# A change to a kernel

A Trainium2 kernel in raw Bass. Each change is traced through the code before it is run; then its result is given, and at the end why.

## The inputs

From the reference program:

~~~python
kernel_name = 'mk_adj_resnorm_d1_adj_r2_4e70a7'
_drawn_inputs = setup_inputs
def setup_inputs(seed: int=0):
    np.random.seed(seed)
    _w = jnp.asarray
    def _rec_inputs():
        import jax
        import jax.numpy as jnp
        _gk = jax.random.key(seed)
        x = -9.806e-05 + 1 * jax.random.normal(jax.random.fold_in(_gk, 1), (8192, 128), jnp.float32)
        _a = jax.random.bernoulli(jax.random.fold_in(_gk, 2), 0.00195312, (8192, 8192))
        _a = jnp.logical_or(_a, jnp.eye(8192, dtype=bool))
        _af = _a.astype(jnp.float32)
        _af = _af * jax.random.uniform(jax.random.fold_in(_gk, 3), (8192, 8192), jnp.float32, 0.05, 1)
        adj = _af
        return (x, adj)
    x, adj = _rec_inputs()
    def _L0_gnn_setup():
        import jax, jax.numpy as jnp
        import numpy as np
        def _lap_mul(A, x):
            d = 1.0 / jnp.sqrt(jnp.sum(A, axis=-1))
            return d[:, None] * (A @ (d[:, None] * x))
        key = jax.random.key(seed)
        k1, k2, k3, k4, k5, k6 = jax.random.split(key, 6)
        N, D_IN, D_OUT = (2048, 128, 128)
        x = jax.random.normal(k1, (N, D_IN), dtype=jnp.float32)
        A = jax.random.uniform(k2, (N, N), dtype=jnp.float32)
        s1 = 1.0 / np.sqrt(D_IN)
        W1 = jax.random.uniform(k3, (D_IN, D_OUT), minval=-s1, maxval=s1, dtype=jnp.float32)
        b1 = jax.random.uniform(k4, (D_OUT,), minval=-s1, maxval=s1, dtype=jnp.float32)
        W2 = jax.random.uniform(k5, (D_IN, D_OUT), minval=-s1, maxval=s1, dtype=jnp.float32)
        b2 = jax.random.uniform(k6, (D_OUT,), minval=-s1, maxval=s1, dtype=jnp.float32)
        return {'x': x, 'A': A, 'W1': W1, 'b1': b1, 'W2': W2, 'b2': b2, 'sigma': 1, 'k': 4}
    _L0_gnn_all = _L0_gnn_setup()
    _L0_gnn_in = {k: v for k, v in _L0_gnn_all.items() if k in ('W1', 'b1', 'W2', 'b2')}
    del _L0_gnn_all
    return {'x': x, 'adj': adj, 'L0_gnn_W1': _L0_gnn_in['W1'], 'L0_gnn_b1': _L0_gnn_in['b1'], 'L0_gnn_W2': _L0_gnn_in['W2'], 'L0_gnn_b2': _L0_gnn_in['b2']}
def setup_inputs(seed=0):
    import zlib
    import numpy as np
    out = dict(_drawn_inputs(seed))
    spreads = {}
    factors = {}
    for name, (base, spread) in spreads.items():
        noise = np.random.default_rng([zlib.crc32(name.encode()), seed]).standard_normal(out[name].shape)
        drawn = base * np.exp(spread * noise) if base else spread * noise
        out[name] = jnp.asarray(drawn.astype(out[name].dtype))
    for name, factor in factors.items():
        out[name] = (out[name] * factor).astype(out[name].dtype)
    return out
~~~

## The kernel

This version passes the check below. Parts that the changes do not touch are left out, as marked.

~~~python
from contextlib import ExitStack
import concourse.bass as bass
from concourse import mybir
F32 = mybir.dt.float32
F32R = mybir.dt.float32r
BF16 = mybir.dt.bfloat16
U32 = mybir.dt.uint32
I32 = mybir.dt.int32
ALU = mybir.AluOpType
ACT = mybir.ActivationFunctionType
AX_X = mybir.AxisListType.X
P = 128
BLK = 512
TPB = BLK // P
GT = 8
KNN = 4
TOP = 8
KEEP = 3
BANKS1 = 6
LAG = 2
EPS_D2 = 1e-10
EPS_LN = 1e-5
ds = bass.ds
def gnn_resnorm(nc, x, xT, adjb, W1, b1, W2, b2, out):
    N, D = x.shape
    NT = N // P
    NB = N // BLK
    NG = NT // GT
    BPG = GT // TPB
    IBS = NB // GT
    QW = 2048
    NQ = N // QW
    HW = 2 * BLK
    NH = N // HW
    NC = NQ * TOP
# ... lines 36 to 42 stand in the diff
        return [(r + KEEP + 1 + k) % NB for k in range(NB)]
    kept_slots = [STREAM + sum(e + 1 for e in range(1, d)) for d in range(1, KEEP + 2)]
    SLOTS1 = kept_slots[KEEP]
    def slot1(r, k):
        if k < PER_ROW:
            use, slot = divmod(r * PER_ROW + k, STREAM)
        else:
            d = k - PER_ROW + 1
            use, at = divmod(r, d + 1)
# ... lines 52 to 68 left out
    for r, jb in pass1:
# ... lines 70 to 78 left out
    with whole:
# ... lines 80 to 82 left out
        def sem(name):
            return whole.enter_context(nc.semaphore(name))
        def psum(name, shape):
            return whole.enter_context(nc.psum_tensor(name, shape, F32))
        sb = maker(whole)
        aggT = sb("aggT", [P, N])
        y1 = sb("y1", [P, NT * D])
        w1 = sb("w1", [P, D])
        w2 = sb("w2", [P, D])
        b1b = sb("b1b", [P, D])
        ident = sb("ident", [P, P])
        ones = sb("ones", [P, P])
        half = sb("half", [P, GT * KNN])
        neghalf = sb("neghalf", [P, GT])
        iota_c = sb("iota_c", [P, NC])
        quarter_at = sb("quarter_at", [P, NC])
        rs_all = sb("rs_all", [P, NT])
        d1_all = sb("d1_all", [P, NT])
        d2_all = sb("d2_all", [P, NT])
        sq_all = sb("sq_all", [P, NT])
        s_all = sb("s_all", [P, NT * KNN])
        nb_all = sb("nb_all", [P, NT * KNN], U32)
# ... lines 105 to 114 stand in the diff
        agg_zeroed = sem("agg_zeroed")
        loaded = [sem(f"loaded{k}") for k in range(SLOTS1)]
        rows_added = sem("rows_added")
# ... lines 118 to 126 left out
        p2_rows = sem("p2_rows")
        usum_ready = sem("usum_ready")
        z_ready = sem("z_ready")
        zstep = sem("zstep")
        z_done = sem("z_done")
# ... lines 132 to 139 stand in the diff
        gram_free = sem("gram_free")
        gram_ready = sem("gram_ready")
        quarter_ready = sem("quarter_ready")
        quarter_keyed = sem("quarter_keyed")
        quarter_free = sem("quarter_free")
        knn_step = sem("knn_step")
        grp_step = sem("grp_step")
        v_ready = sem("v_ready")
# ... lines 148 to 153 stand in the diff
        xg_loaded = sem("xg_loaded")
        xtg_loaded = sem("xtg_loaded")
        psx_ready = sem("psx_ready")
        yw_done = sem("yw_done")
        yw_stored = sem("yw_stored")
        a_loaded = [sem(f"a_loaded{k}") for k in range(IBS * BPG)]
        block_used = sem("block_used")
        prod_ready = sem("prod_ready")
        prod_free = sem("prod_free")
# ... lines 163 to 167 left out
        ofin_ready = sem("ofin_ready")
        fin_ready = sem("fin_ready")
        fin_step = sem("fin_step")
# ... lines 171 to 180 left out
        acc = s1("acc", [P, WB])
        scope.close()
        right = ExitStack()
# ... lines 184 to 202 stand in the diff
        xw_g = s3("xw_g", [P, GT * D])
        stat_h = s3("stat_h", [P, 2, P], F32R)
        stat_l = s3("stat_l", [P, 2, P], F32R)
        cand = s3("cand", [P, 2, NC])
        cand_at = s3("cand_at", [P, GT, NC], U32)
        cand_f = cand_at[:].bitcast(F32)
        pick = s3("pick", [P, GT, NC])
        topv = s3("topv", [P, GT, TOP])
        top_at = s3("top_at", [P, GT, TOP], U32)
        top_f = s3("top_f", [P, GT, KNN])
        nb_f = s3("nb_f", [P, GT, KNN])
# ... lines 214 to 220 stand in the diff
        right.close()
        right = ExitStack()
        sr = maker(right)
        gsum = y1
        rows4 = sr("rows4", [P, 2, 4 * KNN, D], F32, "right")
        idx_c = sr("idx_c", [P, 2, 4 * KNN], U32, "right")
        s_c = sr("s_c", [P, 2, 4 * KNN], F32, "right")
        ofin = sr("ofin", [P, 2, IBS, BLK], F32, "right")
        xb = sr("xb", [P, 2, GT, D], F32, "right")
        res = sr("res", [P, GT, D], F32, "right")
# ... lines 231 to 238 left out
        a_tail = sr("a_tail", [P, IBS * BPG, WB], F32, "right")
# ... lines 240 to 242 left out
        def apart(eng):
            eng.sem_inc(wait_carrier, 1)
# ... lines 245 to 249 left out
        def _(sp):
# ... lines 251 to 259 left out
            for r in range(NB):
                for k, jb in enumerate(columns(r)):
# ... lines 262 to 264 left out
                    sp.dma_start(ring1[:, slot, :], adjb[r, jb]).then_inc(loaded[slot], 16)
                    if r == 0 and k == 0:
                        sp.dma_start(y1[:].rearrange("p (t f) -> p t f", f=D), x_t).then_inc(consts_loaded, 16)
            for m, (ib, jb) in enumerate(pass2):
                if m < R2:
                    slot_free(m, uses1(m))
                else:
                    was_ib, was_jb = pass2[m - R2]
                    if was_jb == NB - 1:
                        sp.wait_ge(p2_rows, was_ib + 1)
                    else:
                        sp.wait_ge(p2_blocks, m - R2 + 1 - was_ib)
                sp.dma_start(ring2[:, m % R2, :], adjb[ib, jb]).then_inc(loaded[m % R2], 16)
            def load_a(g, q, ring, slots):
                s = g * GT + q
                for i in range(IBS * BPG):
                    c, b = divmod(i, BPG)
                    if slots[i] == i and len(set(slots)) == 3:
                        if i == 0:
                            sp.wait_ge(prod_ready, s * IBS + IBS)
                    elif slots[i] != i:
                        sp.wait_ge(block_used, s * IBS + 1)
                    elif b == 0:
                        sp.wait_ge(block_used, s * IBS + c - 1)
                    else:
                        sp.wait_ge(prod_ready, s * IBS + c + 1)
                    sp.dma_start(ring[:, slots[i], :], adjb[q * IBS + c, g * BPG + b]).then_inc(a_loaded[i], 16)
            sp.wait_ge(p2_rows, LONE)
# ... lines 293 to 296 left out
            sp.wait_ge(gram_ready, NH * NT)
            sp.wait_ge(quarter_keyed, NQ * NT)
# ... lines 299 to 302 left out
        def _(pool):
            n = [0]
            def made(ins):
                n[0] += 1
                ins.then_inc(pool_consts, 1)
# ... lines 308 to 320 left out
            with pool.Fori(0, NB) as ib:
                pool.wait_ge(rs_ready, ib + 1)
                pool.tensor_tensor(d1_c[:], rs_c[:], neghalf[:, 0:TPB], ALU.pow).then_inc(d1_ready, 1)
            pool.wait_ge(usum_ready, NB)
            pool.memset(aggT[:], 0.0).then_inc(agg_zeroed, 1)
            def add_squares(t):
                for q in range(NQ):
                    pool.wait_ge(quarter_ready, t * NQ + q + 2)
                    pool.tensor_tensor(keys[:, q, :], keys[:, q, :], sqb[:, q * QW:(q + 1) * QW], ALU.add
                                       ).then_inc(quarter_keyed, 1)
            def store_table(g):
# ... lines 332 to 374 stand in the diff
            pool.wait_ge(yw_stored, 16 * NG)
            with pool.Fori(0, (NT // 4) // 2) as half_s:
                s = half_s * 2
                for par in range(2):
                    pool.wait_ge(gsum_done, s + par + 1)
                    pool.tensor_copy(idx_c[:, par, :], nb_all[:, ds((s + par) * (4 * KNN), 4 * KNN)]
# ... lines 381 to 388 left out
        @block.scalar
        def _(act):
            for count in (gram_free, quarter_ready, ycur_ready):
# ... lines 392 to 398 stand in the diff
                act.activation(rs_c[:], ps_rs[:, 0:TPB], ACT.Copy).then_inc(rs_ready, 1)
                act.activation(rs_all[:, ds(ib * TPB, TPB)], ps_rs[:, 0:TPB], ACT.Copy)
                act.wait_ge(d1_ready, ib + 1)
                for k in range(TPB):
                    ys = y1[:, ds(ib * WB // TPB + k * D, D)]
                    act.activation(ys, ys, ACT.Copy, scale=d1_c[:, k:k + 1])
                act.activation(d1_all[:, ds(ib * TPB, TPB)], d1_c[:], ACT.Copy).then_inc(y1_ready, 1)
            with act.Fori(0, KEEP + 1) as ib:
                row1(ib)
            with act.Fori(0, LONE // BANKS1) as six:
                for k in range(BANKS1):
                    saved = six * BANKS1 + k
                    act.wait_ge(p1_rows, saved + 1)
                    act.activation(aggT[:, ds(saved * BLK, BLK)], banks1[k], ACT.Copy).then_inc(agg_saved, 1)
# ... lines 413 to 425 stand in the diff
                ins.then_inc(stat_ready, 1)
            def scores(t, par, last=False):
                for h in range(NH):
                    act.wait_ge(gram_ready, t * NH + h + 1)
                    q = h // 2
                    if h % 2 == 0:
                        act.wait_ge(quarter_free, t * NQ + q + 1)
                    ins = act.activation(keys[:, q, (h % 2) * HW:(h % 2 + 1) * HW],
                                         gb[:, 2 * (h % 2):2 * (h % 2) + 2, :].rearrange("p a b -> p (a b)"),
                                         ACT.Copy)
                    ins.then_inc(gram_free, 1) if h % 2 == 0 else ins.then_inc(quarter_ready, 1)
                    if h == 0 and not last:
                        stationary(t + 1, 1 - par)
            def load_group(g):
                if not isinstance(g, int) or g > 0:
                    act.wait_ge(yw_stored, 16 * g)
                act.dma_start(xw_g[:], xT[:, ds(g * (GT * P), GT * P)]).then_inc(xtg_loaded, 16)
            def load_x(g):
                act.dma_start(ystage[:], x_t[:, ds(g * GT, GT), :]).then_inc(xg_loaded, 16)
            def exp_group(g):
                act.wait_ge(r_ready, g + 1)
                if not isinstance(g, int) or g > 0:
                    act.wait_ge(ystage_ready, g)
                act.activation(s_g[:].rearrange("p a b -> p (a b)"), r_g[:].rearrange("p a b -> p (a b)"),
                               ACT.Exp, scale=-0.5).then_inc(s_ready, 1)
            def next_rows(g, more=True):
                act.wait_ge(ystage_ready, g + 1)
                act.wait_ge(prod_ready, (g * GT + 1) * IBS)
                act.activation(ycur[:], ystage[:].rearrange("p t f -> p (t f)"), ACT.Copy).then_inc(ycur_ready, 1)
                act.wait_ge(ycur_ready, g + 2)
                if more:
                    load_x(g + 1)
            def group(g, product, first=False, last=False):
                if product:
# ... lines 460 to 468 stand in the diff
                with act.Fori(0, pairs // 2) as half_k:
                    k = half_k * 2
                    scores(g * GT + 2 + k, 0)
                    scores(g * GT + 3 + k, 1)
                if last:
# ... lines 474 to 484 stand in the diff
            with act.Fori(LAG, NG - 1) as g:
# ... lines 486 to 493 stand in the diff
            act.wait_ge(gram_ready, NH * NT)
            act.wait_ge(pool_consts, CONSTS + 1)
            def finish(q, par, more):
# ... lines 497 to 499 left out
                act.dma_start(out_t[:, ds(q * GT, GT), :], y_out[:, par]).then_inc(y_stored[par], 16)
# ... lines 501 to 505 left out
            with act.Fori(0, (GT - 2) // 2) as half_q:
                q = half_q * 2
# ... lines 508 to 512 left out
                act.wait_ge(y_stored[par], 16 * (GT // 2 + 1))
        @block.tensor
        def _(pe):
# ... lines 516 to 522 stand in the diff
                    pe.wait_ge(rows_added, (NB - 1) * (r + 1))
                    if r >= 1:
                        pe.wait_ge(y1_ready, r)
                    for it in range(TPB):
                        for jt in range(TPB):
                            mm = pe.matmul(ps_rs[:, it:it + 1], acc[:, jt * BLK + it * P:jt * BLK + (it + 1) * P],
                                           ones[:, 0:1], start=(jt == 0), stop=(jt == TPB - 1))
                    mm.then_inc(rowsum_ready, 1)
                    continue
                slot, use = slot1(r, columns(r).index(jb))
# ... lines 533 to 535 left out
                if jb >= r:
                    pe.wait_ge(y1_ready, jb + 1)
                for jt in range(TPB):
                    mm = pe.matmul(banks1[r % BANKS1], y1[:, (jb * TPB + jt) * D:(jb * TPB + jt + 1) * D],
# ... lines 540 to 542 left out
                mm.then_inc(p1_rows if done1[r, jb][0] else p1_blocks, 1)
            def z_product(r):
# ... lines 545 to 547 left out
                for it in range(TPB):
                    mm = pe.matmul(ps_z[:, it * D:(it + 1) * D], usum[:, it * P:(it + 1) * P], w1[:],
                                   start=True, stop=True)
                mm.then_inc(z_ready, 1)
            def z_transpose(r):
                pe.wait_ge(z_done, r + 1)
                if r >= 1:
                    pe.wait_ge(zl_done, r)
# ... lines 556 to 569 stand in the diff
                if first and ib >= 1:
# ... lines 571 to 577 stand in the diff
                for z_step, v in z_after.get((ib, jb), ()):
# ... lines 579 to 601 stand in the diff
                        pe.matmul(bank, stat_h[:, par, :], zTh[:, cols], start=True, stop=False)
# ... lines 603 to 675 stand in the diff
            dve.sem_inc(yw_done, 1)
            for r in range(NB):
                before, _ = slot1(r, 0)
                for k in range(1, NB):
# ... lines 680 to 687 left out
                    dve.tensor_tensor(acc[:], ring1[:, before, :] if k == 1 else acc[:], ring1[:, slot, :],
                                      ALU.add).then_inc(rows_added, 1)
            dve.wait_ge(p1_rows, NB)
            dve.wait_ge(consts_loaded, 4 * 16)
            def finish_z(v, ib):
                at = 7 * v
                dve.tensor_copy(d1_z[:], d1_all[:, ds(ib * TPB, TPB)]).then_inc(zstep, 1)
# ... lines 695 to 697 left out
                for it in range(TPB):
                    dve.scalar_tensor_tensor(out=z_c[:, it, :], in0=ps_z[:, it * D:(it + 1) * D],
                                             scalar=d1_z[:, it:it + 1], in1=b1b[:], op0=ALU.mult,
                                             op1=ALU.add).then_inc(zstep, 1)
# ... lines 702 to 706 left out
                for it in range(TPB):
                    ins = dve.tensor_tensor_reduce(out=junk[:, it, :], in0=z_c[:, it, :], in1=z_c[:, it, :],
                                                   scale=1.0, scalar=0.0, op0=ALU.mult, op1=ALU.add,
                                                   accum_out=sq_c[:, it:it + 1])
                ins.then_inc(zstep, 1)
                dve.wait_ge(zstep, at + 7)
                dve.tensor_copy(sq_all[:, ds(ib * TPB, TPB)], sq_c[:]).then_inc(z_done, 1)
                dve.wait_ge(zh_done, v + 1)
                cols = ds(ib * BLK, BLK)
                dve.tensor_tensor(zTl[:, cols], ps_zt, zTh[:, cols].bitcast(F32),
                                  ALU.subtract).then_inc(zl_done, 1)
            for ib in range(LONE, NB):
                v = ib - LONE
                dve.wait_ge(z_ready, v + 1)
                dve.tensor_copy(usum[:], banks1[ib % BANKS1]).then_inc(usum_ready, 1)
                finish_z(v, ib)
            dve.wait_ge(agg_saved, LONE)
            with dve.Fori(0, LONE // 2) as half_two:
                for par in range(2):
# ... lines 726 to 747 stand in the diff
                    dve.wait_ge(quarter_keyed, (g * GT + k) * NQ + q + 1)
                    c8 = cand[:, k % 2, q * TOP:(q + 1) * TOP]
                    apart(dve)
# ... lines 751 to 753 left out
                    dve.max_index(cand_at[:, k, q * TOP:(q + 1) * TOP], c8, keys[:, q, :]
                                  ).then_inc(quarter_free, 1)
                dve.max(topv[:, k, :], cand[:, k % 2, :]).then_inc(knn_step, 1)
# ... lines 757 to 767 stand in the diff
                    dve.wait_ge(r_ready, g)
                dve.wait_ge(knn_step, (g * GT + GT) * (NQ + 1))
                sq = sq_all[:, ds(g * GT, GT)].unsqueeze(2).to_broadcast([P, GT, KNN])
                dve.scalar_tensor_tensor(out=v_g[:], in0=topv[:, :, 0:KNN], scalar=-2.0, in1=sq,
                                         op0=ALU.mult, op1=ALU.add).then_inc(grp_step, 1)
                dve.wait_ge(grp_step, at + 1)
                dve.tensor_scalar(v_g[:], v_g[:], 0.0, EPS_D2, ALU.max, ALU.add).then_inc(v_ready, 1)
# ... lines 775 to 777 left out
                dve.tensor_tensor(cand_f, cand_f, quarter_at[:].unsqueeze(1).to_broadcast([P, GT, NC]),
                                  ALU.add).then_inc(grp_step, 1)
                dve.wait_ge(grp_step, at + 4)
                for k in range(KNN):
# ... lines 782 to 787 left out
                    dve.tensor_tensor(pick[:], pick[:], cand_f, ALU.mult).then_inc(grp_step, 1)
                    dve.wait_ge(grp_step, at + 6 + 3 * k)
                    dve.tensor_reduce(nb_f[:, :, k], pick[:], AX_X, ALU.add).then_inc(grp_step, 1)
# ... lines 791 to 820 stand in the diff
                dve.tensor_copy(s_c[:, par, :], s_all[:, ds(s * (4 * KNN), 4 * KNN)]).then_inc(scal_ready, 1)
                dve.wait_ge(scal_ready, s + 1)
                dve.wait_ge(gathered[par], (s - par) * (4 * KNN * 8) + 16 * 4 * KNN)
                for k in range(KNN):
                    if k:
                        dve.wait_ge(gs_step, s * 3 + k)
                    for i in range(4):
                        to = gsum[:, ds(s * (4 * D) + i * D, D)]
                        j = i * KNN + k
                        if k == 0:
                            ins = dve.tensor_scalar(to, rows4[:, par, j, :], s_c[:, par, j:j + 1], None, ALU.mult)
                        else:
                            ins = dve.scalar_tensor_tensor(out=to, in0=rows4[:, par, j, :],
# ... lines 834 to 860 stand in the diff
                dve.wait_ge(gsum_done, 2 * q + 4)
                if not isinstance(q, int) or q > 0:
# ... lines 863 to 869 stand in the diff
                    dve.wait_ge(b2_loaded, 16)
# ... lines 871 to 877 stand in the diff
                                                   in1=xb[:, par, i, :], op0=ALU.mult, op1=ALU.add)
                ins.then_inc(norm_step, 1)
                dve.wait_ge(norm_step, at + 3)
                for i in range(GT):
                    ins = dve.bn_stats(stats[:, i, :], res[:, i, :])
                ins.then_inc(norm_step, 1)
                dve.wait_ge(norm_step, at + 4)
                apart(dve)
                for i in range(GT):
                    ins = dve.bn_aggr(mv[:, i, :], stats[:, i, :])
                ins.then_inc(var_ready, 1)
# ... lines 889 to 892 left out
                for i in range(GT):
                    ins = dve.tensor_scalar(y_out[:, par, i, :], res[:, i, :], mv[:, i, 0:1], rstd[:, i:i + 1],
                                            ALU.subtract, ALU.mult)
                ins.then_inc(y_ready, 1)
# ... lines 897 to 929 left out
~~~

## The check

Each version is built for the chip and then run in the instruction-level simulator with its race detector on. The run must end, and the outputs must be finite and agree with the reference within bounds. A version can fail by a data race, a semaphore race, a deadlock, NaN or inf, wrong values, a read of memory that it has not written, or a refusal by the build. The simulator fills memory that was never written with NaN and refuses most reads of bytes that still belong to an earlier tile. The race detector takes semaphore waits and drains, with what follows from them, as order. Queue order serves between TensorE's matmuls and transposes, except in the row-tile case below; on another engine it does not order a compute instruction's write after an earlier compute instruction's read, whatever the distance. It also counts as data races, when nothing orders them, two engines on one PSUM bank and 32-partition quadrant, reads included; two matmuls from different row tiles of one tiling mode into one bank and quadrant; and two Pool instructions in which different Q7 cores both read or both write the same 16 partitions, the cores being counted from each operand's start partition. A wait on an engine's compute instruction covers its earlier compute instructions. Most reads of SBUF or PSUM bytes last written under another tensor's name are refused, padding included.

## Change 1, to the kernel above

~~~diff
--- before.py
+++ after.py
@@ -36,7 +36,7 @@
     STREAM = 7
     PER_ROW = NB - KEEP
     LONE = NB - 1 - KEEP
-    R2 = 6
+    R2 = 4
     WB = TPB * BLK
     assert D == P and IBS == 2 and NB == 16 and NG > LAG + 1 and LONE % BANKS1 == 0
     def columns(r):
@@ -105,10 +105,10 @@
         rs_c = sb("rs_c", [P, TPB])
         d1_c = sb("d1_c", [P, TPB])
         gb = psum("gb", [P, 4, BLK])
-        pp = psum("pp", [P, 2, BLK])
-        px = psum("px", [P, 2, BLK])
+        pp = psum("pp", [P, 2, IBS, BLK])
+        px = pp[:, 1]
         ps_rs, ps_z, ps_zt = (gb[:, k, :] for k in range(3))
-        banks1 = [px[:, 0, :], px[:, 1, :], gb[:, 3, :], pp[:, 1, :], gb[:, 1, :], gb[:, 2, :]]
+        banks1 = [px[:, 0, :], px[:, 1, :], gb[:, 3, :], pp[:, 0, 1, :], gb[:, 1, :], gb[:, 2, :]]
         consts_loaded = sem("consts_loaded")
         pool_consts = sem("pool_consts")
         wait_carrier = sem("wait_carrier")
@@ -132,8 +132,7 @@
         zt_ready = sem("zt_ready")
         zh_done = sem("zh_done")
         zl_done = sem("zl_done")
-        sq_step = sem("sq_step")
-        diag_ready = sem("diag_ready")
+        zsq_ready = sem("zsq_ready")
         sqb_ready = sem("sqb_ready")
         sqb_done = sem("sqb_done")
         stat_ready = sem("stat_ready")
@@ -148,6 +147,7 @@
         r_ready = sem("r_ready")
         s_ready = sem("s_ready")
         pool_step = sem("pool_step")
+        d2_ready = sem("d2_ready")
         ystage_ready = sem("ystage_ready")
         ycur_ready = sem("ycur_ready")
         nb_ready = sem("nb_ready")
@@ -184,19 +184,20 @@
         sr = maker(right)
         zTh = sr("zTh", [P, N], F32R, "right")
         zTl = sr("zTl", [P, N], F32R, "right")
+        sqb = sr("sqb", [P, N], F32, "right")
         scope = ExitStack()
         s2 = maker(scope)
         ring2 = s2("ring2", [P, R2, WB])
         usum = s2("usum", [P, BLK])
         z_c = s2("z_c", [P, TPB, D])
         junk = s2("junk", [P, TPB, D])
+        zsq = s2("zsq", [P, BLK])
         d1_z = s2("d1_z", [P, TPB])
         sq_c = s2("sq_c", [P, TPB])
         scope.close()
         scope = ExitStack()
         s3 = maker(scope)
         keys = y1[:, :].rearrange("p (s w) -> p s w", w=QW)
-        sqb = sr("sqb", [P, N], F32, "right")
         a_ring = s3("a_ring", [P, 3, WB])
         ycur = s3("ycur", [P, GT * D])
         ystage = s3("ystage", [P, GT, D])
@@ -214,7 +215,6 @@
         v_g = s3("v_g", [P, GT, KNN])
         r_g = s3("r_g", [P, GT, KNN])
         s_g = s3("s_g", [P, GT, KNN])
-        sq_c4 = s3("sq_c4", [P, 2, TPB])
         sum_a = s3("sum_a", [P, GT])
         sum_b = s3("sum_b", [P, GT])
         d2_g = s3("d2_g", [P, GT])
@@ -332,43 +332,51 @@
                 pool.wait_ge(yw_done, g + 2)
                 pool.dma_start(yw_t[:, ds(g * GT, GT), :], xw_g[:].rearrange("p (t f) -> p t f", f=D)
                                ).then_inc(yw_stored, 16)
-            def weights(g):
+            def distance_root(g):
                 pool.wait_ge(v_ready, g + 1)
                 pool.tensor_tensor(r_g[:].rearrange("p a b -> p (a b)"), v_g[:].rearrange("p a b -> p (a b)"),
                                    half[:], ALU.pow).then_inc(r_ready, 1)
+            def row_weights(g):
                 pool.wait_ge(s_ready, g + 1)
                 pool.tensor_copy(s_all[:, ds(g * (GT * KNN), GT * KNN)], s_g[:].rearrange("p a b -> p (a b)"))
                 pool.tensor_tensor(sum_a[:], s_g[:, :, 0], s_g[:, :, 1], ALU.add).then_inc(pool_step, 1)
                 pool.tensor_tensor(sum_b[:], s_g[:, :, 2], s_g[:, :, 3], ALU.add).then_inc(pool_step, 1)
-                pool.wait_ge(pool_step, 5 * g + 2)
+                pool.wait_ge(pool_step, 4 * g + 2)
                 pool.tensor_tensor(sum_a[:], sum_a[:], sum_b[:], ALU.add).then_inc(pool_step, 1)
-                pool.wait_ge(pool_step, 5 * g + 3)
+                pool.wait_ge(pool_step, 4 * g + 3)
                 pool.tensor_tensor(sum_b[:], sum_a[:], rs_all[:, ds(g * GT, GT)], ALU.add).then_inc(pool_step, 1)
-                pool.wait_ge(pool_step, 5 * g + 4)
+                pool.wait_ge(pool_step, 4 * g + 4)
                 pool.wait_ge(yw_done, g + 1)
-                pool.tensor_tensor(d2_g[:], sum_b[:], neghalf[:], ALU.pow).then_inc(pool_step, 1)
-                pool.wait_ge(pool_step, 5 * g + 5)
+                pool.tensor_tensor(d2_g[:], sum_b[:], neghalf[:], ALU.pow).then_inc(d2_ready, 1)
+            def scaled_rows(g):
+                pool.wait_ge(d2_ready, g + 1)
                 pool.tensor_copy(d2_all[:, ds(g * GT, GT)], d2_g[:])
                 pool.wait_ge(xg_loaded, 16 * (g + 1))
                 pool.tensor_tensor(ystage[:], ystage[:], d2_g[:].unsqueeze(2).to_broadcast([P, GT, D]),
                                    ALU.mult).then_inc(ystage_ready, 1)
-            def group(g, first=False, second=False):
+            def group(g, first=False):
                 add_squares(g * GT)
                 add_squares(g * GT + 1)
                 if not first:
-                    if not second:
-                        store_table(g - 2)
-                    weights(g - 1)
-                with pool.Fori(2, GT) as k:
+                    distance_root(g - 1)
+                add_squares(g * GT + 2)
+                if not first:
+                    row_weights(g - 1)
+                add_squares(g * GT + 3)
+                if not first:
+                    scaled_rows(g - 1)
+                with pool.Fori(4, GT) as k:
                     add_squares(g * GT + k)
-            pool.wait_ge(sqb_done, NB + 2)
+                if not first:
+                    store_table(g - 1)
+            pool.wait_ge(sqb_done, NB)
             group(0, first=True)
-            group(1, second=True)
-            with pool.Fori(2, NG) as g:
+            with pool.Fori(1, NG) as g:
                 group(g)
-            store_table(NG - 2)
-            weights(NG - 1)
+            distance_root(NG - 1)
+            row_weights(NG - 1)
             store_table(NG - 1)
+            scaled_rows(NG - 1)
             pool.wait_ge(gram_ready, NH * NT)
             pool.memset(eps_c[:], EPS_LN).then_inc(pool_consts, 1)
             pool.wait_ge(nb_ready, NG)
@@ -392,7 +400,6 @@
                 act.sem_inc(count, 1)
             for count in y_stored:
                 act.sem_inc(count, 16)
-            act.sem_inc(sqb_done, 2)
             act.wait_ge(consts_loaded, 4 * 16)
             def row1(ib):
                 act.wait_ge(rowsum_ready, ib + 1)
@@ -413,13 +420,18 @@
                     row1(saved + (KEEP + 1))
             act.wait_ge(rowsum_ready, NB)
             act.wait_ge(p1_rows, NB)
-            def high_part(v, ib):
+            def high_part(v, ib, par):
                 act.wait_ge(zt_ready, v + 2)
+                act.activation(zsq[:], ps_zt, ACT.Square).then_inc(zsq_ready, 1)
                 act.activation(zTh[:, ds(ib * BLK, BLK)], ps_zt, ACT.Copy).then_inc(zh_done, 1)
-            with act.Fori(0, NB - LONE) as v:
-                high_part(v, v + LONE)
-            with act.Fori(0, LONE) as ib:
-                high_part(ib + (NB - LONE), ib)
+                act.wait_ge(sqb_ready, v + 1)
+                act.activation(sqb[:, ds(ib * BLK, BLK)], px[:, par, :], ACT.Copy, scale=-0.5).then_inc(sqb_done, 1)
+            with act.Fori(0, (NB - LONE) // 2) as half_v:
+                for par in range(2):
+                    high_part(half_v * 2 + par, half_v * 2 + (LONE + par), par)
+            with act.Fori(0, LONE // 2) as half_b:
+                for par in range(2):
+                    high_part(half_b * 2 + (NB - LONE + par), half_b * 2 + par, par)
             def stationary(t, par):
                 for dst, src in ((stat_h, zTh), (stat_l, zTl)):
                     ins = act.activation(dst[:, par, :], src[:, ds(t * P, P)].bitcast(F32), ACT.Copy)
@@ -460,9 +472,7 @@
                     next_rows(g - LAG)
                 scores(g * GT, 0)
                 scores(g * GT + 1, 1)
-                if first:
-                    load_x(0)
-                else:
+                if not first:
                     exp_group(g - 1)
                     load_group(g - 1)
                 pairs = GT - 2 if not last else GT - 4
@@ -474,11 +484,8 @@
                     scores(g * GT + GT - 2, 0)
                     scores(g * GT + GT - 1, 1, last=True)
             act.wait_ge(zl_done, NB)
-            with act.Fori(0, NB // 2) as half_b:
-                for par in range(2):
-                    b = half_b * 2 + par
-                    act.wait_ge(sqb_ready, b + 3)
-                    act.activation(sqb[:, ds(b * BLK, BLK)], px[:, par, :], ACT.Copy).then_inc(sqb_done, 1)
+            act.wait_ge(p2_rows, LONE)
+            load_x(0)
             stationary(0, 0)
             group(0, False, first=True)
             group(1, False)
@@ -486,8 +493,8 @@
                 group(g, True)
             group(NG - 1, True, last=True)
             next_rows(NG - 2)
+            load_group(NG - 1)
             exp_group(NG - 1)
-            load_group(NG - 1)
             next_rows(NG - 1, more=False)
             def norm_load(q, par):
                 act.dma_start(xb[:, par], x_t[:, ds(q * GT, GT), :]).then_inc(xb_loaded[par], 16)
@@ -516,7 +523,6 @@
             pe.wait_ge(pool_consts, CONSTS)
             for count in (z_ready, zt_ready):
                 pe.sem_inc(count, 1)
-            pe.sem_inc(sqb_ready, 2)
             begun = set()
             for r, jb in pass1:
                 if jb is None:
@@ -556,14 +562,22 @@
                 for it in range(TPB):
                     mm = pe.transpose(ps_zt[:, it * P:(it + 1) * P], z_c[:, it, :], ident[:])
                 mm.then_inc(zt_ready, 1)
+            def z_squares(r):
+                pe.wait_ge(zsq_ready, r + 1)
+                if r >= 2:
+                    pe.wait_ge(sqb_done, r - 1)
+                mm = pe.matmul(px[:, r % 2, :], ones[:], zsq[:], start=True, stop=True)
+                mm.then_inc(sqb_ready, 1)
             FULL = NB - LONE
             z_after = {}
             for v in range(FULL):
                 z_after.setdefault((0, KEEP + 1 + 3 * v), []).append((z_product, v))
-                z_after.setdefault((0, KEEP + 3 + 3 * v), []).append((z_transpose, v))
+                z_after.setdefault((0, KEEP + 2 + 3 * v), []).append((z_transpose, v))
+                z_after.setdefault((0, KEEP + 3 + 3 * v), []).append((z_squares, v))
             for ib in range(1, LONE):
                 z_after.setdefault((ib, ib + KEEP + 1), []).append((z_product, FULL + ib - 1))
-                z_after.setdefault((ib, min(ib + KEEP + 3, NB - 1)), []).append((z_transpose, FULL + ib - 1))
+                z_after.setdefault((ib, min(ib + KEEP + 2, NB - 1)), []).append((z_transpose, FULL + ib - 1))
+                z_after.setdefault((ib, min(ib + KEEP + 3, NB - 1)), []).append((z_squares, FULL + ib - 1))
             pe.wait_ge(agg_saved, LONE)
             for m, (ib, jb) in enumerate(pass2):
                 first = jb == ib + KEEP + 1
@@ -571,7 +585,7 @@
                     pe.wait_ge(usum_ready, FULL + ib - 1)
                 pe.wait_ge(loaded[m % R2], 16 * (uses1(m % R2) + m // R2 + 1))
                 for jt in range(TPB):
-                    mm = pe.matmul(pp[:, ib % 2, :], y1[:, (jb * TPB + jt) * D:(jb * TPB + jt + 1) * D],
+                    mm = pe.matmul(pp[:, 0, ib % 2, :], y1[:, (jb * TPB + jt) * D:(jb * TPB + jt + 1) * D],
                                    ring2[:, m % R2, jt * BLK:(jt + 1) * BLK],
                                    start=(first and jt == 0), stop=(jb == NB - 1 and jt == TPB - 1))
                 mm.then_inc(p2_rows if jb == NB - 1 else p2_blocks, 1)
@@ -579,23 +593,15 @@
                     z_step(v)
             z_product(NB - 1)
             z_transpose(NB - 1)
-            with pe.Fori(0, NB // 2) as half_b:
-                for par in range(2):
-                    b = half_b * 2 + par
-                    pe.wait_ge(diag_ready, b + 1)
-                    pe.wait_ge(sqb_done, b + 1)
-                    mm = pe.matmul(px[:, par, :], ones[:], ystage[:, par * TPB:(par + 1) * TPB, :].rearrange(
-                        "p a b -> p (a b)"), start=True, stop=True)
-                    mm.then_inc(sqb_ready, 1)
+            z_squares(NB - 1)
             pe.wait_ge(zl_done, NB)
             pe.sem_inc(prod_ready, IBS)
-            def scores(t, par):
-                pe.wait_ge(stat_ready, t + 1)
-                for h in range(NH):
+            def score_quarter(t, par, q):
+                for h in range(2 * q, 2 * q + 2):
                     if h % 2 == 0:
-                        pe.wait_ge(gram_free, t * NQ + h // 2 + 1)
+                        pe.wait_ge(gram_free, t * NQ + q + 1)
                     else:
-                        pe.wait_ge(quarter_ready, t * NQ + h // 2 + 1)
+                        pe.wait_ge(quarter_ready, t * NQ + q + 1)
                     for c in range(2):
                         bank = gb[:, 2 * (h % 2) + c, :]
                         cols = slice((2 * h + c) * BLK, (2 * h + c + 1) * BLK)
@@ -603,73 +609,80 @@
                         pe.matmul(bank, stat_h[:, par, :], zTl[:, cols], start=False, stop=False)
                         mm = pe.matmul(bank, stat_l[:, par, :], zTh[:, cols], start=False, stop=True)
                     mm.then_inc(gram_ready, 1)
-            def product(s, c, tail=False, last=False):
-                if last:
-                    pe.wait_ge(ofin_ready, (s - (NG - 1) * GT - 1) * IBS + c + 1)
-                else:
-                    pe.wait_ge(prod_free, s * IBS + c + 1)
-                for b in range(BPG):
-                    i = c * BPG + b
-                    a = (a_tail if tail else a_ring)[:, i if tail else i % 3, :]
-                    pe.wait_ge(a_loaded[i], (s + 1) * 16)
-                    for jt in range(TPB):
-                        k = b * TPB + jt
-                        mm = pe.matmul(pp[:, c, :], ycur[:, k * D:(k + 1) * D], a[:, jt * BLK:(jt + 1) * BLK],
-                                       start=(k == 0), stop=(k == GT - 1))
-                    mm.then_inc(prod_ready if b == BPG - 1 else block_used, 1)
-            def x_w2(g):
+            def a_block(s, par, i, tail=False, last=False):
+                c, b = divmod(i, BPG)
+                if b == 0:
+                    if last:
+                        pe.wait_ge(ofin_ready, (s - (NG - 1) * GT - 2) * IBS + c + 1)
+                    else:
+                        pe.wait_ge(prod_free, s * IBS + c + 1)
+                a = (a_tail if tail else a_ring)[:, i if tail else i % 3, :]
+                pe.wait_ge(a_loaded[i], (s + 1) * 16)
+                for jt in range(TPB):
+                    k = b * TPB + jt
+                    mm = pe.matmul(pp[:, par, c, :], ycur[:, k * D:(k + 1) * D], a[:, jt * BLK:(jt + 1) * BLK],
+                                   start=(k == 0), stop=(k == GT - 1))
+                mm.then_inc(prod_ready if b == BPG - 1 else block_used, 1)
+            def x_w2(g, banks):
                 pe.wait_ge(xtg_loaded, 16 * (g + 1))
-                pe.wait_ge(yw_done, g + 1)
                 for k in range(GT):
-                    mm = pe.matmul(px[:, k // TPB, (k % TPB) * D:(k % TPB + 1) * D], xw_g[:, k * P:(k + 1) * P],
+                    mm = pe.matmul(banks[:, k // TPB, (k % TPB) * D:(k % TPB + 1) * D], xw_g[:, k * P:(k + 1) * P],
                                    w2[:], start=True, stop=True)
                 mm.then_inc(psx_ready, 1)
+            def tile(g, k, par, product):
+                pe.wait_ge(stat_ready, g * GT + k + 1)
+                for q in range(NQ):
+                    score_quarter(g * GT + k, par, q)
+                    if product:
+                        a_block((g - LAG) * GT + k, par, q)
+            def group(g, product, first=False):
+                if product:
+                    pe.wait_ge(ycur_ready, g - LAG + 2)
+                with pe.Fori(0, GT // 2 - 1) as half_k:
+                    for par in range(2):
+                        tile(g, half_k * 2 + par, par, product)
+                tile(g, GT - 2, 0, product)
+                if not first:
+                    if product:
+                        pe.wait_ge(prod_free, ((g - LAG) * GT + GT - 2) * IBS + IBS)
+                    x_w2(g - 1, px)
+                    if product:
+                        pe.wait_ge(yw_done, g + 1)
+                tile(g, GT - 1, 1, product)
+            assert IBS * BPG == NQ
+            group(0, False, first=True)
+            group(1, False)
+            with pe.Fori(LAG, NG) as g:
+                group(g, True)
+            pe.wait_ge(quarter_ready, NQ * NT + 1)
+            pe.wait_ge(gram_free, NQ * NT + 1)
+            x_w2(NG - 1, gb[:, 2:4, :])
+            def tail_step(s, par, last=False):
+                for i in range(IBS * BPG):
+                    a_block(s, par, i, tail=True, last=last)
+            pe.wait_ge(ycur_ready, NG - LAG + 2)
             with pe.Fori(0, GT // 2) as half_k:
-                k = half_k * 2
-                scores(k, 0)
-                scores(k + 1, 1)
-            with pe.Fori(0, GT // 2) as half_k:
-                k = half_k * 2
-                scores(k + GT, 0)
-                scores(k + GT + 1, 1)
-            x_w2(0)
-            with pe.Fori(LAG, NG) as g:
-                with pe.Fori(0, GT // 2) as half_k:
-                    k = half_k * 2
-                    for par in range(2):
-                        scores(g * GT + k + par, par)
-                        pe.wait_ge(ycur_ready, g - LAG + 2)
-                        for c in range(IBS):
-                            product((g - LAG) * GT + k + par, c)
-                x_w2(g - 1)
-            pe.wait_ge(ycur_ready, NG - LAG + 2)
-            for c in range(IBS):
-                product((NG - LAG) * GT, c, tail=True)
-            x_w2(NG - 1)
-            with pe.Fori(1, GT) as k:
-                for c in range(IBS):
-                    product((NG - LAG) * GT + k, c, tail=True)
+                for par in range(2):
+                    tail_step(half_k * 2 + ((NG - LAG) * GT + par), par)
             def last_product(q, par):
                 pe.wait_ge(ofin_ready, IBS * (q + 1))
                 pe.wait_ge(fin_step, q + 1)
                 for c in range(IBS):
                     for it in range(TPB):
-                        mm = pe.matmul(px[:, c, it * D:(it + 1) * D], ofin[:, par, c, it * P:(it + 1) * P],
-                                       w2[:], start=True, stop=True)
+                        mm = pe.matmul(gb[:, 2 * par + c, it * D:(it + 1) * D],
+                                       ofin[:, par, c, it * P:(it + 1) * P], w2[:], start=True, stop=True)
                 mm.then_inc(fin_ready, 1)
-            end = (NG - 1) * GT
+            def last_step(q, par, last):
+                for i in range(IBS * BPG):
+                    if i == BPG and (last or par):
+                        last_product(q - 1, 1 - par)
+                    a_block(q + (NG - 1) * GT, par, i, tail=True, last=last)
             pe.wait_ge(ycur_ready, NG + 1)
-            product(end, 0, True)
-            product(end, 1, True)
-            product(end + 1, 0, True, True)
-            last_product(0, 0)
-            product(end + 1, 1, True, True)
+            last_step(0, 0, False)
+            last_step(1, 1, False)
             with pe.Fori(1, GT // 2) as half_q:
-                q = half_q * 2
                 for par in range(2):
-                    product(q + end + par, 0, True, True)
-                    last_product(q + par - 1, 1 - par)
-                    product(q + end + par, 1, True, True)
+                    last_step(half_q * 2 + par, par, True)
             last_product(GT - 1, 1)
         @block.vector
         def _(dve):
@@ -726,22 +739,11 @@
                     ib = half_two * 2 + par
                     dve.wait_ge(p2_rows, ib + 1)
                     dve.wait_ge(z_ready, ib + (NB - LONE + 1))
-                    dve.tensor_tensor(usum[:], pp[:, par, :], aggT[:, ds(ib * BLK, BLK)],
+                    dve.tensor_tensor(usum[:], pp[:, 0, par, :], aggT[:, ds(ib * BLK, BLK)],
                                       ALU.add).then_inc(usum_ready, 1)
                     finish_z(ib + (NB - LONE), ib)
-            dve.wait_ge(p2_rows, LONE)
-            with dve.Fori(0, NB // 2) as half_b:
-                for par in range(2):
-                    b = half_b * 2 + par
-                    dve.wait_ge(sqb_ready, b + 1)
-                    dve.tensor_copy(sq_c4[:, par, :], sq_all[:, ds(b * TPB, TPB)]).then_inc(sq_step, 1)
-                    dve.wait_ge(sq_step, b + 1)
-                    for k in range(TPB):
-                        ins = dve.tensor_scalar(ystage[:, par * TPB + k, :], ident[:], sq_c4[:, par, k:k + 1],
-                                                -0.5, ALU.mult, ALU.mult)
-                    ins.then_inc(diag_ready, 1)
             dve.sem_inc(quarter_free, NQ)
-            dve.sem_inc(prod_free, IBS)
+            dve.sem_inc(prod_free, 2 * IBS)
             def neighbours(g, k):
                 at = (g * GT + k) * (NQ + 1)
                 for q in range(NQ):
@@ -757,11 +759,11 @@
                 dve.wait_ge(knn_step, at + NQ + 1)
                 apart(dve)
                 dve.max_index(top_at[:, k, :], topv[:, k, :], cand[:, k % 2, :])
-            def add_product(s, q, c):
+            def add_product(s, q, c, par):
                 dve.wait_ge(prod_ready, s * IBS + c + 1 + IBS)
                 cols = q * IBS * BLK + c * BLK
                 cols = ds(cols, BLK) if not isinstance(cols, int) else slice(cols, cols + BLK)
-                dve.tensor_tensor(aggT[:, cols], aggT[:, cols], pp[:, c, :], ALU.add).then_inc(prod_free, 1)
+                dve.tensor_tensor(aggT[:, cols], aggT[:, cols], pp[:, par, c, :], ALU.add).then_inc(prod_free, 1)
             def distances(g):
                 at = g * 16
                 if not isinstance(g, int) or g > 0:
@@ -791,30 +793,30 @@
                 dve.wait_ge(grp_step, at + 16)
                 dve.tensor_copy(nb_all[:, ds(g * (GT * KNN), GT * KNN)], nb_f[:].rearrange("p a b -> p (a b)")
                                 ).then_inc(nb_ready, 1)
-            def table_rows(g):
+            def table_rows(g, banks):
                 dve.wait_ge(psx_ready, g + 1)
-                dve.wait_ge(ystage_ready, g + 1)
+                dve.wait_ge(d2_ready, g + 1)
                 for c in range(2):
                     ins = dve.tensor_tensor(
                         xw_g[:, c * BLK:(c + 1) * BLK].rearrange("p (t f) -> p t f", f=D),
-                        px[:, c, :].rearrange("p (t f) -> p t f", f=D),
+                        banks[:, c, :].rearrange("p (t f) -> p t f", f=D),
                         d2_g[:, c * TPB:(c + 1) * TPB].unsqueeze(2).to_broadcast([P, TPB, D]), ALU.mult)
                 ins.then_inc(yw_done, 1)
-            def group(g, product):
+            def group(g, product, first=False):
                 for k in range(GT):
                     neighbours(g, k)
                     if product:
                         for c in range(IBS):
-                            add_product((g - LAG) * GT + k, k, c)
+                            add_product((g - LAG) * GT + k, k, c, k % 2)
+                    if k == GT - 2 and not first:
+                        table_rows(g - 1, px)
                 distances(g)
             dve.wait_ge(pool_consts, CONSTS)
-            group(0, False)
+            group(0, False, first=True)
+            dve.wait_ge(agg_zeroed, 1)
             group(1, False)
-            table_rows(0)
-            dve.wait_ge(agg_zeroed, 1)
             with dve.Fori(LAG, NG) as g:
                 group(g, True)
-                table_rows(g - 1)
             dve.wait_ge(gram_ready, NH * NT)
             dve.sem_inc(gsum_done, 2)
             def sum_neighbours(s, par):
@@ -834,27 +836,21 @@
                                                            scalar=s_c[:, par, j:j + 1], in1=to,
                                                            op0=ALU.mult, op1=ALU.add)
                     ins.then_inc(gsum_done if k == KNN - 1 else gs_step, 1)
-            s0 = (NG - LAG) * GT
-            add_product(s0, 0, 0)
-            add_product(s0, 0, 1)
-            table_rows(NG - 1)
+            def step(q, par):
+                for c in range(IBS):
+                    add_product(q + (NG - LAG) * GT, q, c, par)
+            table_rows(NG - 1, gb[:, 2:4, :])
             dve.wait_ge(yw_done, NG + 1)
-            dve.sem_inc(fin_step, 1)
-            sum_neighbours(0, 0)
-            add_product(s0 + 1, 1, 0)
-            add_product(s0 + 1, 1, 1)
-            sum_neighbours(1, 1)
-            with dve.Fori(1, GT // 2) as half_q:
-                q = half_q * 2
+            dve.sem_inc(fin_step, 2)
+            with dve.Fori(0, GT // 2) as half_q:
                 for par in range(2):
-                    add_product(q + s0 + par, q + par, 0)
-                    add_product(q + s0 + par, q + par, 1)
-                    sum_neighbours(q + par, par)
+                    step(half_q * 2 + par, par)
+                    sum_neighbours(half_q * 2 + par, par)
             def complete(q, par):
                 for c in range(IBS):
                     dve.wait_ge(prod_ready, (q + (NG - 1) * GT) * IBS + c + 1 + IBS)
                     dve.tensor_tensor(ofin[:, par, c, :], aggT[:, ds(q * (IBS * BLK) + c * BLK, BLK)],
-                                      pp[:, c, :], ALU.add).then_inc(ofin_ready, 1)
+                                      pp[:, par, c, :], ALU.add).then_inc(ofin_ready, 1)
             def norm(q, par):
                 at = q * 5
                 dve.wait_ge(fin_ready, q + 1)
@@ -863,7 +859,7 @@
                     dve.wait_ge(y_ready, q)
                 for c in range(IBS):
                     ins = dve.tensor_tensor(res[:, c * TPB:(c + 1) * TPB, :].rearrange("p t f -> p (t f)"),
-                                            px[:, c, :], gsum[:, ds(q * (GT * D) + c * BLK, BLK)], ALU.add)
+                                            gb[:, 2 * par + c, :], gsum[:, ds(q * (GT * D) + c * BLK, BLK)], ALU.add)
                 ins.then_inc(fin_step, 1)
                 dve.tensor_copy(d2_f[:], d2_all[:, ds(q * GT, GT)]).then_inc(norm_step, 1)
                 if isinstance(q, int) and q == 0:
@@ -871,7 +867,7 @@
                 dve.wait_ge(xb_loaded[par], (q - par) * 8 + 16)
                 dve.tensor_tensor(xb[:, par], xb[:, par], b2b[:].unsqueeze(1).to_broadcast([P, GT, D]),
                                   ALU.add).then_inc(norm_step, 1)
-                dve.wait_ge(fin_step, q + 2)
+                dve.wait_ge(fin_step, q + 3)
                 dve.wait_ge(norm_step, at + 2)
                 for i in range(GT):
                     ins = dve.scalar_tensor_tensor(out=res[:, i, :], in0=res[:, i, :], scalar=d2_f[:, i:i + 1],
~~~

### Trace

1. Hunks in order.
   - R2 goes 6→4.
   - pp becomes [P,2,IBS,BLK], px becomes pp[:,1], and banks1[3] becomes pp[:,0,1].
   - Semaphores: sq_step and diag_ready go; zsq_ready and d2_ready come.
   - sqb is allocated before scope s2; zsq is added; sq_c4 goes.
   - Pool: weights splits into distance_root, row_weights and scaled_rows; store_table(g-1) ends group g.
   - ACT: high_part also squares and evacuates sqb; load_x(0) moves; the tail load precedes exp.
   - PE: z_squares; score_quarter interleaved with a_block; x_w2 between tiles 6 and 7; a new tail.
   - DVE: the diag loop goes; prod_free starts at 4; add_product gets par; table_rows comes after k=6; norm reads gb; fin_step starts at 2.

2. Space. PSUM is gb 4 + pp 4 = 8 banks, as before. In SBUF the right side still holds three 32 KiB tensors. Scope s2 is 32768 + 4·2048 + 32 = 40992 bytes. Scope s3, beside the same 96 KiB, was:
   - a_ring 24576, ycur, ystage and xw_g 12288
   - stat 2048, cand 256, cand_at and pick 2048
   - smaller tensors about 1280

   That is about 42.5 KB, and it fitted. The new s2 is smaller than that.

3. ring2 with four slots. Is reuse counted right? `loaded[m % R2]` waits for `16 * (uses1(m % R2) + m // R2 + 1)`: m=0 gives one use beyond ring1's, m=4 two. SP at m=4 looks at pass2[0]=(0,4) and waits p2_blocks≥1. When was_jb is 15 it waits p2_rows≥was_ib+1. Both follow R2. usum, z_c, junk and zsq now lie over ring1 slot 4 (taking both rings to start the scope; ring1's allocation line is omitted). DVE writes only after `dve.wait_ge(p1_rows, NB)`. ACT writes after rowsum_ready NB and p1_rows NB, and PE reached those through rows_added. The early write of sqb over ring1 has the same cover.

4. z_squares. PE waits zsq_ready≥r+1 and, from r=2, sqb_done≥r-1. ACT for v waits zt_ready≥v+2 (one initial), writes zsq, copies zTh, waits sqb_ready≥v+1, reads px[par] and increments sqb_done.
   - r=0: no px wait is needed from ACT.
   - r=2: sqb_done≥1, so px0 has been read.
   - r=15: sqb_done≥14, so v=13 is read, the same parity.

   zsq(v+1) is written after sqb_ready≥v+1, so PE has read zsq(v). The initial increments of 2 are gone on both sides, and Pool now waits sqb_done≥NB. Parity agrees: v=half_v·2+par, and 4+half_b·2+par is of parity par.

5. Do z_squares banks still hold pass-one rows? Rows 12..15 use banks1[0..3]: px0, px1, gb3, pp[0,1]. z_squares(0) follows usum_ready 1, the DVE copy of row 12; z_squares(1) follows the copy of row 13. Row ib=1 of pass two writes pp[0,1] after usum_ready≥4, the copy of row 15. Rows 4, 5, 10 and 11 are behind agg_saved. Each z_squares matmul is alone in its bank with start=True, so clearing has_written over the bank, as the Trainium skill's PSUM page states, disturbs no open group.

6. Order in z_after. v=0..3: products at jb 4,7,10,13, transposes 5,8,11,14, squares 6,9,12,15. Row 5: product(8) at jb 9, then 10, 11. Row 11: all at jb 15, appended as product, transpose, squares. product(14) needs usum of ib=10, whose p2_rows 11 and z_ready 15 (1+14 products) are met. PE never reaches transpose(v+1) before squares(v), so ACT is not stranded. Both ps_zt reads precede zh_done, which DVE awaits before its own read; no collision.

7. Value: ones.T @ zsq sums feature squares for each node on all partitions, and scale=-0.5 gives the old quantity. The fp32 addition order differs slightly from sq_all; gram rounding is already of that kind.

8. Scope reuse after z. ystage is at offset 28672..32768, in ring2 slot 3. load_x(0) follows `act.wait_ge(p2_rows, LONE)`, which covers every pass-two matmul. stat_h/stat_l fall on junk; zl_done NB covers DVE. cand and pick fall on zsq; the first DVE write follows quarter_keyed, which descends from matmuls after z_squares.

9. Product banks. prod_free starts at 4 and equals 4+2s+c+1 after step s, column c. a_block waits 2s+c+1, hence step s-2: s=0 and 1 pass, s=2 c=0 needs 5. x_w2 waits 2(S+6)+2, which is step S+5, the last odd step, so px has been read. Tile 7 then waits yw_done≥g+1, from table_rows(g-1) (initial 1).

10. Group 1 has no such wait. Can step 1 of group 2 overwrite px before table_rows(0) has read it? Tile 17's first quarter waits gram_free≥69. That needs ACT's tile 16 quarter 3, which waited quarter_free≥68 = 4+64, so DVE finished the four quarters of neighbours(1,7), after table_rows(0). Ordered. x_w2(0) itself follows ACT's px reads through stat_ready.

11. Cycles in group g. DVE table_rows(g-1) needs psx_ready g and d2_ready g.
    - PE needs xtg_loaded 16g. ACT loads after two scores, once yw_stored is 16(g-1), stored at the end of Pool group g-1.
    - d2_ready g comes after add_squares 2; it waits yw_done≥g, from DVE group g-1.
    - Pool's store_table(g-1) stands after all add_squares, so tile 7 is not blocked.

    ycur_ready g, which PE waits at group start, comes from next_rows(g-2) on ystage_ready g-1. No cycle.

12. Pool hazards. pool_step now rises four per group and waits are 4g+2, +3, +4. sum_b's rewrite follows its pow read through d2_ready in scaled_rows. d2_g's rewrite follows scaled_rows' reads, since later pool_step waits cover earlier Pool instructions, and DVE's through yw_done≥g+1. s_g is guarded by ystage_ready, r_g by s_ready, v_g by r_ready.

13. Tail. ACT: next_rows(NG-2) issues load_x(NG-1), then load_group, exp, next_rows(NG-1). PE waits quarter_ready and gram_free at NQ·NT+1, so gb is evacuated before x_w2(NG-1). DVE table_rows precedes its steps, yw_done reaches NG+1, Pool stores, then scaled_rows gives ystage_ready NG. ycur_ready NG admits tail_step, and NG+1 follows prod_ready ((NG-1)·GT+1)·IBS from it. The d2_all write precedes that ystage increment, which reaches DVE through ycur and prod_ready.

14. Last phase. a_block last waits ofin_ready (q-2)·2+c+1: q=2 waits for complete(0). last_product(q) waits fin_step≥q+1 with initial 2, hence norm(q-2), on gb pair 2·par. norm's own wait q+3 equals 2+q+1. last_product(1) into gb[2:4] is after table_rows, since ofin_ready comes later on DVE. ofin[par] is rewritten after prod_ready of step q+2, past last_product(q). DVE's final loop is not printed; PE's demands are no stricter than before. SP's a_tail counts (2s-1, 2s) still match the block order 0..3.

15. Weighing: no fault was found. The riskiest new access is px shared by products, x_w2 and table_rows; it is closed by `pe.wait_ge(yw_done, g + 1)` and, for the first group, the gram_free/quarter_free chain of step 10. Remaining doubt lies in omitted lines and rounding of nearest-neighbour keys. The forecast is a pass.

Verdict before the run: it passes the check (chance of passing: 85 in 100).

### Result

The version failed with a data race.

~~~text
PsumBankConflict: PSUM bank conflict (core 0): PE WRITE(pp) and the earlier DVE READ(pp) both use PSUM bank 6, partitions 0-31, and nothing orders them: the earlier instruction is DVE instruction #781 and engine PE is only synchronized with DVE instructions through #776.
Prior Instruction I-7835 : DVE TensorTensor wait:S[prod_ready]>=R[DVE_tmp_7832] out=[dt.float32@aggT_set+5120:[[8192, 128], [1, 512]]] in=[dt.float32@aggT_set+5120:[[8192, 128], [1, 512]], dt.float32@pp_set+1024:[[2048, 128], [1, 512]]] op=AluOpType.add  update:S[prod_free]++1
Current Instruction I-5609 :  PE Matmult wait:S[xtg_loaded]>=R[PE_tmp_5606] out=[dt.float32@pp_set+1024:[[2048, 128], [1, 128]]] in=[dt.float32@w2_set:[[128, 128], [1, 128]], dt.float32@xw_g_set:[[1024, 128], [1, 128]]] start_tensor_calc=True stop_tensor_calc=True tile_size=(128, 128) tile_position=(0, 0) 
~~~

## Trying a fix

The message sets PE's `x_w2` matmul into `pp` offset 1024, bank 6 (`px[:, 0]`), against DVE #781, the `add_product` reading that bank into `aggT` offset 5120: k=5, c=0. PE is ordered only through DVE #776. With S = (g-LAG)*GT, `x_w2` waits for `prod_free` 2(S+6)+2 = 2S+14. The change starts `prod_free` at `2 * IBS` = 4, so step s, column c brings it to 4+2s+c+1. Hence 2S+14 means step S+4 is finished; step 9 of the trace misread it as S+5. The last odd step before `x_w2` brings the count to 2S+15 and 2S+16, so the wait must ask for 2S+16. Lowering the initial count instead would break the two-step lead of `a_block`, whose own waits are right.

~~~diff
--- before.py
+++ after.py
@@ -645,5 +645,5 @@
                 if not first:
                     if product:
-                        pe.wait_ge(prod_free, ((g - LAG) * GT + GT - 2) * IBS + IBS)
+                        pe.wait_ge(prod_free, ((g - LAG) * GT + GT - 1) * IBS + IBS)
                     x_w2(g - 1, px)
                     if product:
~~~

The wait becomes 2S+16, reached only when DVE has read both columns of step S+5, so both banks of `px` are free. No cycle arises: PE has already issued step S+6, and DVE needs only step S+5's products and earlier keys for those reads. `table_rows` comes later on DVE. Group 1 makes no products and needs no such wait. The remaining risk is a second fault in the tail or last phase, which the failed run may not have reached. Chance of passing: 86 in 100.

The patched version passed the check.

The run confirms that the count 2S+16 closes the race and that no further fault stops the check, in the tail included; the patched version was not run on a chip. The patch cures the fault: `x_w2` now follows both adds of step S+5. It gives up only the overlap of `x_w2` with those adds, which column 1 of tile 7 awaits anyway, and no part of the change.

## Why change 1 failed

The rule that decides is in the message and on the Trainium skill's PSUM page: no two engines on one PSUM bank and quadrant at once. A chip would be harmed if DVE lags: a collision error and wrong reads, or unread products overwritten. Before the change `px` was a tensor apart from the products in `pp`, so no product's read could meet `x_w2`.

The trace in hindsight. Step 9 went wrong where it says "step S+5, the last odd step, so px has been read." Its own formula was checked on s=0, 1 and 2 for `a_block` but not evaluated for this guard. With g=2, S=0, the guard asks for 14, while step 5 brings 15 and 16. That was enough to show it before the run.

Tile 6 does not help: its `a_block` waits also end at 2S+14.

Step 15 then named the right place, `px` shared by products and `x_w2`, but closed it with `pe.wait_ge(yw_done, g + 1)`. That line stands after `x_w2` and orders only the next product behind `table_rows`; it cannot protect the earlier reads. Step 10's chain, recounted, does hold for group 1, where no product precedes `x_w2`.

To carry over. When a change alters the starting value of a buffer's free semaphore, or adds a wait on it, put each wait constant back into the count formula and solve for the use it covers, above all where a different writer borrows part of the buffer.
